# A change to a kernel

A Trainium2 kernel in raw Bass. Each change is traced through the code before it is run; then its result is given, and at the end why.

## The inputs

From the reference program:

~~~python
kernel_name = 'mk_adaln_d1_jaxref_r8_4a8789'
_drawn_inputs = setup_inputs
def setup_inputs(seed: int=0):
    np.random.seed(seed)
    _w = jnp.asarray
    def _L0_attn_setup():
        import jax, jax.numpy as jnp
        import numpy as np
        N_HEAD = 16
        key = jax.random.key(seed)
        k1, k2, k3 = jax.random.split(key, 3)
        B, T, C = (4, 256, 256)
        x = jax.random.normal(k1, (B, T, C), dtype=jnp.float32)
        w_attn = jax.random.normal(k2, (C, 3 * C), dtype=jnp.float32) * (1.0 / np.sqrt(C))
        b_attn = jnp.zeros((3 * C,), dtype=jnp.float32)
        w_proj = jax.random.normal(k3, (C, C), dtype=jnp.float32) * (1.0 / np.sqrt(C))
        b_proj = jnp.zeros((C,), dtype=jnp.float32)
        return {'x': x, 'w_attn': w_attn, 'b_attn': b_attn, 'w_proj': w_proj, 'b_proj': b_proj}
    _L0_attn_in = _L0_attn_setup()
    def _L0_ffn_setup():
        import jax, jax.numpy as jnp
        import numpy as np
        GROUP_SIZE = 64
        def ternary_quant(w_fp32, g=GROUP_SIZE):
            w = w_fp32.astype(jnp.bfloat16)
            w_g = w.reshape(-1, g)
            scale = jnp.clip(jnp.mean(jnp.abs(w_g), axis=-1, keepdims=True), 1e-08, None)
            q = jnp.clip(jnp.round(w_g / scale), -1, 1)
            w_hat = (q * scale).reshape(w.shape)
            return w + jax.lax.stop_gradient(w_hat - w)
        def rms_norm(x):
            eps = jnp.finfo(x.dtype).eps.astype(jnp.float32)
            xf = x.astype(jnp.float32)
            inv = jax.lax.rsqrt(jnp.mean(xf * xf, axis=-1, keepdims=True) + eps)
            return (xf * inv).astype(x.dtype)
        key = jax.random.key(seed)
        k1, k2, k3 = jax.random.split(key, 3)
        B, S, D = (2, 256, 256)
        H = 4 * D
        x = jax.random.normal(k1, (B, S, D), dtype=jnp.float32).astype(jnp.bfloat16)
        w_gate_up = jax.random.normal(k2, (2 * H, D), dtype=jnp.float32) * 0.02
        w_proj = jax.random.normal(k3, (D, H), dtype=jnp.float32) * 0.02
        return {'x': x, 'w_gate_up': w_gate_up, 'w_proj': w_proj}
    _L0_ffn_in = _L0_ffn_setup()
    _L0_c = _w((lambda *s: np.random.randn(*s).astype(np.float32) * 0.05)(4, 256))
    _L0_wmod = _w((lambda *s: np.random.randn(*s).astype(np.float32) * 0.05)(256, 6 * 256) * 256 ** (-0.5))
    _d = {'L0_attn_x': _L0_attn_in['x'], 'L0_attn_w_attn': _L0_attn_in['w_attn'], 'L0_attn_b_attn': _L0_attn_in['b_attn'], 'L0_attn_w_proj': _L0_attn_in['w_proj'], 'L0_attn_b_proj': _L0_attn_in['b_proj'], 'L0_ffn_w_gate_up': _L0_ffn_in['w_gate_up'], 'L0_ffn_w_proj': _L0_ffn_in['w_proj'], 'L0_c': _L0_c, 'L0_wmod': _L0_wmod}
    _x0 = _d['L0_attn_x']
    _d['L0_attn_x'] = jax.random.normal(jax.random.fold_in(jax.random.key(seed), 1), (4, 256, 256), dtype=_x0.dtype)
    del _x0
    return _d
def setup_inputs(seed=0):
    import zlib
    import numpy as np
    out = dict(_drawn_inputs(seed))
    spreads = {'L0_attn_b_attn': (0.0, 0.293), 'L0_attn_b_proj': (0.0, 0.303)}
    factors = {}
    for name, (base, spread) in spreads.items():
        noise = np.random.default_rng([zlib.crc32(name.encode()), seed]).standard_normal(out[name].shape)
        drawn = base * np.exp(spread * noise) if base else spread * noise
        out[name] = jnp.asarray(drawn.astype(out[name].dtype))
    for name, factor in factors.items():
        out[name] = (out[name] * factor).astype(out[name].dtype)
    return out
~~~

## The kernel

This version passes the check below. Parts that the changes do not touch are left out, as marked.

~~~python
from contextlib import ExitStack
import concourse.bass as bass
from concourse import mybir
F32 = mybir.dt.float32
F32R = mybir.dt.float32r
BF16 = mybir.dt.bfloat16
U16 = mybir.dt.uint16
ALU = mybir.AluOpType
ACT = mybir.ActivationFunctionType
AX = mybir.AxisListType
P = 128
LN_EPS = 1e-5
RMS_EPS = 2.0 ** -23
GROUP = 64
MASKED = -1e30
TERMS = [(0, 0), (0, 1), (0, 2), (1, 0), (1, 1), (2, 0)]
SHIFT_PARTS = 2
def adaln_block(nc, x, w_attn, b_attn, w_proj, b_proj, w_gate_up, w_down, c, wmod, out):
    B, T, C = x.shape
    H = 16
    D = C // H
    CT = C // P
    QB = T // P
    HID = w_down.shape[1]
    HT = HID // P
    GT = 2 * HT
    HU = 4
    NU = H // HU
    UW = HU * 3 * P
    SCALE = float(D) ** -0.5
    KS = len(TERMS) * D
    KX = KS + SHIFT_PARTS
    scratch = nc.dram_tensor("qk_parts", (2, 3, 2, C, T), BF16, kind="Internal").ap()
    ctx = ExitStack()
    with ctx:
        def sb(name, shape, dt=F32):
            return ctx.enter_context(nc.sbuf_tensor(name, shape, dt))
        def sem(name):
# ... lines 39 to 45 stand in the diff
        bqk = sb("bqk", [P, 2 * CT])
# ... lines 47 to 76 stand in the diff
        vareps = sb("vareps", [P, QB])
        rstd = sb("rstd", [P, QB])
# ... lines 79 to 121 stand in the diff
        wT_done, wT_ready = sem("wT_done"), sem("wT_ready")
        var_ready, rstd_ready, xn_ready, xnT_done, h_ready = (
            sem("var_ready"), sem("rstd_ready"), sem("xn_ready"), sem("xnT_done"), sem("h_ready"))
        qkv_done, qk_ready, v_ready, part_ready, parts_out, stack_in = (
            sem("qkv_done"), sem("qk_ready"), sem("v_ready"), sem("part_ready"), sem("parts_out"), sem("stack_in"))
        scores_done, max_ready, maxT_done, shift_ready, shift_in = (
            sem("scores_done"), sem("max_ready"), sem("maxT_done"), sem("shift_ready"), sem("shift_in"))
        st_done, probs_ready, pv_done, y_ready, proj_done, x1_ready, xr_ready = (
            sem("st_done"), sem("probs_ready"), sem("pv_done"), sem("y_ready"), sem("proj_done"), sem("x1_ready"), sem("xr_ready"))
        var2_ready, rstd2_ready, xn2_ready, xn2T_done, h2_ready, h2lo_ready = (
            sem("var2_ready"), sem("rstd2_ready"), sem("xn2_ready"), sem("xn2T_done"), sem("h2_ready"), sem("h2lo_ready"))
        gu_done, silu_ready, hid_ready, sq_ready, down_done, ss_done, ms_ready, rinv_ready, out_ready, out_sent = (
            sem("gu_done"), sem("silu_ready"), sem("hid_ready"), sem("sq_ready"), sem("down_done"), sem("ss_done"),
            sem("ms_ready"), sem("rinv_ready"), sem("out_ready"), sem("out_sent"))
        QCH = 3
        QW = NQ // QCH
        QG = QW // GROUP
# ... lines 139 to 148 stand in the diff
                    sp.wait_ge(part_ready, 3 * b + i + 1)
                    if b >= 2 and i == 0:
                        sp.wait_ge(stack_in, 16 * 2 * len(TERMS) * (b - 1))
# ... lines 152 to 161 stand in the diff
                                     scratch[b % 2, part, qk].rearrange("(h d) n -> d h n", d=D)).then_inc(stack_in, 16)
            def send_shift(b):
                sp.wait_ge(shift_ready, 2 * (b + 1))
                for i in range(SHIFT_PARTS):
                    sp.dma_start(qst[b % 2][KS + i:KS + i + 1, :, :], mparts[:, i, :]).then_inc(shift_in, 16)
            def send_out(b):
# ... lines 168 to 177 stand in the diff
        def _(pool):
            steps = [0]
            def link(ins):
                steps[0] += 1
                ins.then_inc(pool_step, 1)
                pool.wait_ge(pool_step, steps[0])
            nc.gpsimd.memset(ident[:, :], 0.0).then_inc(pool_step, 1)
            nc.gpsimd.memset(ident16[:, :], 0.0).then_inc(pool_step, 1)
# ... lines 186 to 193 stand in the diff
            nc.gpsimd.affine_select(out=maskq[:, :, :], in_=maskq[:, :, :], compare_op=ALU.is_ge, fill=MASKED, base=0,
                                    pattern=[[0, HU], [-1, P]], channel_multiplier=1).then_inc(const_ready, 1)
            nc.gpsimd.affine_select(out=maskk[:, :, :], in_=maskk[:, :, :], compare_op=ALU.is_ge, fill=MASKED, base=0,
                                    pattern=[[0, HU], [1, P]], channel_multiplier=-1).then_inc(const_ready, 1)
            for a in range(2):
# ... lines 199 to 210 stand in the diff
            def residual(b):
                pool.wait_ge(gate_ready, b + 1)
                if b == 0:
                    pool.wait_ge(bias_in, 48)
                if b >= 1:
                    pool.wait_ge(x1_ready, b)
# ... lines 217 to 236 stand in the diff
            act.dma_start(c_sb[:, :], c).then_inc(c_in, 16)
            act.dma_start(wmod_sb[:, :, :], wmod.rearrange("(t p) n -> p t n", p=P)).then_inc(wmod_in, 16)
            act.dma_start(bqk_rows[:, :], b_attn[0:2 * C].rearrange("(t p) -> t p", p=P)).then_inc(bias_in, 16)
            act.dma_start(bv[:, :], b_attn[2 * C:3 * C].unsqueeze(0).to_broadcast([P, C])).then_inc(bias_in, 16)
# ... lines 241 to 247 left out
            def modulated(b, src, scale, shift, outs, done, waits):
                for s, n in waits:
                    act.wait_ge(s, n)
                for t in range(CT):
                    for o in outs:
# ... lines 253 to 258 stand in the diff
                    waits.append((modc_ready, 1))
# ... lines 260 to 267 stand in the diff
                    act.wait_ge(qkv_done, 3 * b + s + 1)
                    for t in range(CT):
                        nc.scalar.activation(qk32[:, 2 * s + t, :], U[0][:, s, t * T:(t + 1) * T], ACT.Identity,
                                             bias=bqk[:, 2 * s + t:2 * s + t + 1]).then_inc(qk_ready, 1)
# ... lines 272 to 278 left out
            def ffn(b):
                waits = [(xn2T_done, b + 1)]
                if b >= 1:
                    waits.append((gu_done, (HT // 2) * b))
                    waits.append((h2lo_ready, b))
                modulated(b, X[1], 6, 4, (h2, h2p[:, 0, :, :]), h2_ready, waits)
                for u in range(HT // 2):
                    act.wait_ge(gu_done, (HT // 2) * b + u + 1)
                    n = (HT // 2) * b + u
                    if n >= 2:
                        act.wait_ge(hid_ready, n - 1)
                    nc.scalar.activation(sg[:, u % 2, :], U[u % 2][:, 0, :], ACT.Silu).then_inc(silu_ready, 1)
                for u in range(HT // 2):
# ... lines 292 to 317 stand in the diff
            steps = [0]
            def link(ins):
                steps[0] += 1
                ins.then_inc(dve_step, 1)
                dve.wait_ge(dve_step, steps[0])
# ... lines 323 to 336 left out
            def modulation():
# ... lines 338 to 342 left out
                for j in (2, 6):
                    last = nc.vector.tensor_scalar_add(modc[:, j:j + 2, :], modc[:, j:j + 2, :], 1.0)
                    if j == 2:
# ... lines 346 to 367 stand in the diff
                    mv = wmask[:, cols].rearrange("p (g n) -> p g n", n=GROUP)
                    link(nc.vector.tensor_scalar(wmask[:, cols].bitcast(U16), wb[:, cols].bitcast(U16), 0x7FFF, None,
                                                 ALU.bitwise_and))
                    link(nc.vector.tensor_reduce(wabs[:, gs], mv, axis=AX.X, op=ALU.add))
                    link(nc.vector.tensor_scalar_mul(wmean[:, gs], wabs[:, gs], 1.0 / GROUP))
                    link(nc.vector.tensor_scalar_max(wscale[:, gs], wmean[:, gs], 1e-8))
                    link(nc.vector.tensor_scalar_mul(wthr[:, gs], wscale[:, gs], 257.0 / 512.0))
                    nc.vector.tensor_tensor(mv, mv, wthr[:, gs].unsqueeze(2).to_broadcast([P, QG, GROUP]),
                                            ALU.is_gt).then_inc(wmask_ready, 1)
            def ternary_end():
                for i in range(QCH):
# ... lines 379 to 404 stand in the diff
                    dst = vz[b % 2][:, kb, :, :].rearrange("p (j a) n -> p j (a n)", a=2)
                    src = U[0][:, 2, kb * C:(kb + 1) * C].rearrange("p (j a n) -> p j a n", a=2, n=D)
                    bias = bv[:, :].rearrange("p (j a n) -> p j a n", a=2, n=D)
                    for a in range(2):
                        nc.vector.tensor_tensor(dst[:, :, 48 * a:48 * a + D], src[:, :, a, :], bias[:, :, a, :],
                                                ALU.add).then_inc(v_ready, 1)
            def parts(b):
                dve.wait_ge(qk_ready, 4 * (b + 1))
                if b >= 1:
# ... lines 414 to 425 stand in the diff
                    hs = slice(HU * u, HU * u + HU)
                    nc.vector.tensor_reduce(nmax[:, 1, hs], U[u % 2][:, 0:2, :].rearrange("p a (h n) -> p (a h) n", n=T),
                                            axis=AX.X, op=ALU.max, negate=True).then_inc(max_ready, 1)
                    nc.vector.tensor_reduce(nmax[:, 0, hs], U[u % 2][:, 2, :].rearrange("p (h n) -> p h n", n=P),
                                            axis=AX.X, op=ALU.max, negate=True).then_inc(max_ready, 1)
            def shifts(b):
                dve.wait_ge(maxT_done, b + 1)
                if b >= 1:
                    dve.wait_ge(shift_in, 32 * b)
                nc.vector.tensor_copy(mparts[:, 0, :], X[1][0:H, 0:T]).then_inc(shift_ready, 1)
                dve.wait_ge(shift_ready, 2 * b + 1)
                nc.vector.tensor_tensor(mparts[:, 1, :], X[1][0:H, 0:T], mparts[:, 0, :], ALU.subtract).then_inc(shift_ready, 1)
            def attention(b):
# ... lines 439 to 450 left out
                dve.wait_ge(dve_step, steps[0])
                dve.wait_ge(xr_ready, QB * (b + 1))
                if b >= 1:
# ... lines 454 to 461 stand in the diff
                for u in range(HT // 2):
                    dve.wait_ge(silu_ready, (HT // 2) * b + u + 1)
# ... lines 464 to 468 left out
            def output(b):
# ... lines 470 to 477 left out
                dve.wait_ge(dve_step, steps[0])
                if b >= 1:
                    dve.wait_ge(out_sent, 16 * b)
# ... lines 481 to 506 stand in the diff
                pe.wait_ge(bias_in, 48)
                last = nc.tensor.transpose(X[0][:, CT * B:CT * B + 2 * CT], bqk_rows[:, :], ident[0:2 * CT, 0:2 * CT])
                last.then_inc(csilT_ready, 1)
                pe.wait_ge(csT_ready, 2)
                pe.wait_ge(wmod_in, 16)
                for n, j in enumerate((0, 1, 3, 4)):
                    for t in range(CT):
                        o = X[1][:, (2 * n + t) * B:(2 * n + t + 1) * B]
                        for k in range(CT):
                            last = mm(o, wmod_sb[:, k, j * C + t * P:j * C + (t + 1) * P], csT[:, k, :],
# ... lines 517 to 531 stand in the diff
                        last = nc.tensor.transpose(dst[:, t * T + q * P:t * T + (q + 1) * P],
                                                   xn[:, q, t * P:(t + 1) * P], ident[:, :])
# ... lines 534 to 548 stand in the diff
                            last = mm(U[0][:, s, t * T:(t + 1) * T], wat[:, k, s * C + t * P:s * C + (t + 1) * P],
                                      hT[:, k, :], start=(k == 0), stop=(k == CT - 1))
                    last.then_inc(qkv_done, 1)
                for q in range(QB):
                    for k in range(CT):
                        last = mm(U[0][:, 2, q * C:(q + 1) * C], hT[:, k, q * P:(q + 1) * P], wat[:, k, 2 * C:3 * C],
                                  start=(k == 0), stop=(k == CT - 1))
                last.then_inc(qkv_done, 1)
# ... lines 557 to 568 stand in the diff
                    for i in range(2):
                        for a in range(2):
# ... lines 571 to 575 left out
                    for a in range(HU):
                        h = HU * u + a
                        mm(U[u % 2][:, 2, a * P:(a + 1) * P], q_[0:KS, h, 0:P], k_[0:KS, h, 0:P],
# ... lines 579 to 596 stand in the diff
                    for i in range(2):
                        for a in range(2):
# ... lines 599 to 603 left out
                    for a in range(HU):
                        h = HU * u + a
                        mm(U[u % 2][:, 2, a * P:(a + 1) * P], k_[0:KX, h, P:T], q_[0:KX, h, P:T],
# ... lines 607 to 617 stand in the diff
                    for den in range(2):
                        for a in range(2):
                            for kb in range(QB):
# ... lines 621 to 634 left out
                for q in range(QB):
                    for k in range(CT):
# ... lines 637 to 649 stand in the diff
                        for i in range(2):
                            col = g * HID + (2 * u + i) * P
                            for n in range(2 * CT):
# ... lines 653 to 664 stand in the diff
                        last = mm(X[1][:, q:q + 1], hsq[:, i, q * P:(q + 1) * P], onescol[:, :],
# ... lines 666 to 672 stand in the diff
                    for i in range(4):
                        if n < GT * CT // 4:
                            t, g = n // (GT // 4), 4 * (n % (GT // 4)) + i
                            src = g * C + t * P
                            if g < GT:
                                pe.wait_ge(wq_ready, 1 if g < GT // 2 else 2)
                        else:
                            g = 2 * (n - GT * CT // 4) + i // 2
# ... lines 681 to 699 stand in the diff
    import numpy as np
    import concourse.bacc as bacc
# ... lines 702 to 705 left out
    for name in INS:
        a = np.ascontiguousarray(inputs[name])
        arrays[f"in_{name}"] = a
        args.append(nc.dram_tensor(f"in_{name}", a.shape, mb.dt.from_np(a.dtype), kind="ExternalInput").ap())
    shape = arrays["in_L0_attn_x"].shape
    args.append(nc.dram_tensor("out_x", shape, mb.dt.float32, kind="ExternalOutput").ap())
# ... lines 712 to 714 left out
~~~

## The check

Each version is built for the chip and then run in the instruction-level simulator with its race detector on. The run must end, and the outputs must be finite and agree with the reference within bounds. A version can fail by a data race, a semaphore race, a deadlock, NaN or inf, wrong values, a read of memory that it has not written, or a refusal by the build. The simulator fills memory that was never written with NaN and refuses most reads of bytes that still belong to an earlier tile.

## Change 1, to the kernel above

~~~diff
--- before.py
+++ after.py
@@ -39,7 +39,6 @@
             return ctx.enter_context(nc.semaphore(name))
         xs = sb("xs", [P, B, QB, C])
         c_sb = sb("c_sb", [B, C])
-        wmod_sb = sb("wmod_sb", [P, CT, 6 * C])
         wat = sb("wat", [P, CT, 3 * C])
         wpr = sb("wpr", [P, CT, C])
         bqk_rows = sb("bqk_rows", [2 * CT, P])
@@ -47,30 +46,24 @@
         bv = sb("bv", [P, C])
         bpr = sb("bpr", [P, C])
         NQ = GT * C + CT * HID
-        wraw = sb("wraw", [P, NQ])
-        wb = sb("wb", [P, NQ], BF16)
+        wguT = sb("wguT", [P, CT, 2 * HID], F32R)
+        wdnT = sb("wdnT", [P, HT, C], F32R)
         wabs = sb("wabs", [P, NQ // GROUP])
         wmean = sb("wmean", [P, NQ // GROUP], BF16)
         wscale = sb("wscale", [P, NQ // GROUP], BF16)
         wthr = sb("wthr", [P, NQ // GROUP])
-        wsign = sb("wsign", [P, NQ], BF16)
         wmask = sb("wmask", [P, NQ], BF16)
-        wmag = sb("wmag", [P, NQ], BF16)
-        wguT = sb("wguT", [P, CT, 2 * HID], F32R)
-        wdnT = sb("wdnT", [P, HT, C])
         ident = sb("ident", [P, P])
         ident16 = sb("ident16", [P, P], BF16)
         maskq = sb("maskq", [P, HU, P], BF16)
         maskk = sb("maskk", [P, HU, P], BF16)
         onesz = sb("onesz", [P, 2, 32])
         onescol = sb("onescol", [P, 1])
+        pick = sb("pick", [B, B, P])
         expo = sb("expo", [P, QB])
         csil = c_sb
         csT = sb("csT", [P, CT, B])
-        csB = sb("csB", [P, CT, B, P])
         modc = sb("modc", [P, 8, B])
-        graw = sb("graw", [P, 2, C])
-        gsgn = sb("gsgn", [P, 2, C])
         gate = sb("gate", [P, B, 2, C])
         bnst = sb("bnst", [P, QB, 6])
         stat = sb("stat", [P, QB, 2])
@@ -79,43 +72,51 @@
         xn = sb("xn", [P, QB, C])
         hT = sb("hT", [P, CT, T])
         qk32 = sb("qk32", [P, 2 * CT, T])
-        qkr = sb("qkr", [P, 2 * CT, T])
         qkp = sb("qkp", [P, 3, 2 * CT, T], BF16)
-        qst = [sb("qst0", [KX, H, T], BF16),
-               wmod_sb[0:KX, :, :].rearrange("p t n -> p (t n)")[:, 0:H * T // 2].bitcast(BF16).rearrange("p (h n) -> p h n", n=T)]
+        qst = [sb("qst0", [KX, H, T], BF16)]
         kst = [sb(f"kst{i}", [KX, H, T], BF16) for i in range(2)]
         vz = [sb(f"vz{i}", [P, QB, H, 32]) for i in range(2)]
         nmax = sb("nmax", [P, QB, H])
         mparts = sb("mparts", [H, SHIFT_PARTS, T], BF16)
-        probs = wraw[:, :].rearrange("p (u n) -> p u n", n=UW)
         rden = sb("rden", [P, T])
-        yT = gsgn
-        xr = graw
+        yT = sb("yT", [P, CT, T])
         gb_ = sb("gb_", [P, C])
-        csB_flat = csB[:, :, :, :].rearrange("p t b n -> p (t b n)")
-        att = csB_flat[:, 0:QB * C].rearrange("p (q c) -> p q c", c=C)
-        x1 = csB_flat[:, QB * C:2 * QB * C].rearrange("p (q c) -> p q c", c=C)
-        h2 = wb[:, 0:2 * CT * T].bitcast(F32).rearrange("p (t n) -> p t n", n=T)
-        sg = wb[:, 2 * CT * T:2 * CT * T + 8 * T].bitcast(F32).rearrange("p (a n) -> p a n", a=2)
-        h2p = sb("h2p", [P, 2, CT, T], F32R)
-        hb = wsign[:, 0:2 * HT * T].bitcast(F32).rearrange("p (h n) -> p h n", n=T)
-        hsq = wmask[:, 0:2 * HT * T].bitcast(F32).rearrange("p (h n) -> p h n", n=T)
+        xr = sb("xr", [P, QB, C])
+        att = sb("att", [P, QB, C])
+        x1 = sb("x1", [P, QB, C])
+        h2 = sb("h2", [P, CT, T])
+        sg = sb("sg", [P, 2, 2 * T])
         ms = sb("ms", [P, QB])
         rinv = sb("rinv", [P, QB])
         od = att
         ob = sb("ob", [P, QB, C])
+        with ExitStack() as start:
+            def early(name, shape, dt=F32):
+                return start.enter_context(nc.sbuf_tensor(name, shape, dt))
+            wraw = early("wraw", [P, NQ])
+            wb = early("wb", [P, NQ], BF16)
+            wsign = early("wsign", [P, NQ], BF16)
+            wmod_sb = early("wmod_sb", [P, CT, 6 * C])
+            grow = early("grow", [B, 3, 2 * C])
+        probs = sb("probs", [P, NU, UW])
+        hb = sb("hb", [P, HT, T])
+        hsq = sb("hsq", [P, HT, T])
+        hp = sb("hp", [P, 2, HT, T], F32R)
+        h2p = sb("h2p", [P, 2, CT, T], F32R)
+        qst.append(sb("qst1", [KX, H, T], BF16))
         U = [ctx.enter_context(nc.psum_tensor(f"U{i}", [P, 3, 512], F32)) for i in range(2)]
         X = [ctx.enter_context(nc.psum_tensor(f"X{i}", [P, 512], F32)) for i in range(2)]
         x_in = [sem(f"x_in{b}") for b in range(B)]
         c_in, wmod_in, wat_in, wpr_in, bias_in = sem("c_in"), sem("wmod_in"), sem("wat_in"), sem("wpr_in"), sem("bias_in")
         wraw_in = sem("wraw_in")
-        const_ready = sem("const_ready")
+        const_ready, vz_zero, ones_ready = sem("const_ready"), sem("vz_zero"), sem("ones_ready")
+        grow_done, grow_ready, hhi_ready, hlo_ready = sem("grow_done"), sem("grow_ready"), sem("hhi_ready"), sem("hlo_ready")
         pool_step = sem("pool_step")
         act_step = sem("act_step")
         dve_step = sem("dve_step")
-        csil_ready, csilT_ready, csT_ready, csB_ready = sem("csil_ready"), sem("csilT_ready"), sem("csT_ready"), sem("csB_ready")
-        modc_done, modc_ready, graw_done, graw_ready, gate_ready = (
-            sem("modc_done"), sem("modc_ready"), sem("graw_done"), sem("graw_ready"), sem("gate_ready"))
+        csil_ready, csilT_ready, csT_ready = sem("csil_ready"), sem("csilT_ready"), sem("csT_ready")
+        modc_done, modc_ready, gate_done, gate_ready = (
+            sem("modc_done"), sem("modc_ready"), sem("gate_done"), sem("gate_ready"))
         wb_ready, wscale_ready, wmask_ready, wsign_ready, wmag_ready, wq_ready = (
             sem("wb_ready"), sem("wscale_ready"), sem("wmask_ready"), sem("wsign_ready"), sem("wmag_ready"), sem("wq_ready"))
         whs_ready = sem("whs_ready")
@@ -139,10 +140,10 @@
         block = ctx.enter_context(nc.Block())
         @block.sync
         def _(sp):
-            for b in range(B):
+            sp.dma_start(xs[:, 0, :, :], x[0].rearrange("(q p) c -> p q c", p=P)).then_inc(x_in[0], 16)
+            sp.dma_start(wat[:, :, :], w_attn.rearrange("(t p) n -> p t n", p=P)).then_inc(wat_in, 16)
+            for b in range(1, B):
                 sp.dma_start(xs[:, b, :, :], x[b].rearrange("(q p) c -> p q c", p=P)).then_inc(x_in[b], 16)
-                if b == 0:
-                    sp.dma_start(wat[:, :, :], w_attn.rearrange("(t p) n -> p t n", p=P)).then_inc(wat_in, 16)
             sp.dma_start(wpr[:, :, :], w_proj.rearrange("(t p) n -> p t n", p=P)).then_inc(wpr_in, 16)
             def send_parts(b):
                 for i in range(3):
@@ -152,10 +153,10 @@
                     sp.dma_start(scratch[b % 2, i].rearrange("s (t p) n -> p (s t) n", p=P),
                                  qkp[:, i, :, :]).then_inc(parts_out, 16)
                 sp.wait_ge(parts_out, 48 * (b + 1))
-                if b == 1:
-                    sp.wait_ge(gate_ready, B)
                 if b >= 2:
                     sp.wait_ge(st_done, NU * (b - 1))
+                if b == 1:
+                    sp.wait_ge(gate_done, B)
                 for t, parts in enumerate(TERMS):
                     for stack, qk, part in ((qst, 0, parts[1]), (kst, 1, parts[0])):
                         sp.dma_start(stack[b % 2][t * D:(t + 1) * D, :, :],
@@ -168,10 +169,13 @@
                 sp.wait_ge(out_ready, b + 1)
                 sp.dma_start(out[b].rearrange("(q p) c -> p q c", p=P), ob[:, :, :]).then_inc(out_sent, 16)
             send_parts(0)
+            send_parts(1)
+            send_shift(0)
             for b in range(B):
-                send_shift(b)
+                if b + 2 < B:
+                    send_parts(b + 2)
                 if b + 1 < B:
-                    send_parts(b + 1)
+                    send_shift(b + 1)
                 send_out(b)
             sp.wait_ge(out_sent, 16 * B)
         @block.gpsimd
@@ -186,8 +190,9 @@
             nc.gpsimd.memset(maskq[:, :, :], 0.0).then_inc(pool_step, 1)
             nc.gpsimd.memset(maskk[:, :, :], 0.0).then_inc(pool_step, 1)
             nc.gpsimd.memset(onesz[:, :, :], 0.0).then_inc(pool_step, 1)
-            steps[0] = 5
-            pool.wait_ge(pool_step, 5)
+            nc.gpsimd.memset(pick[:, :, :], 0.0).then_inc(pool_step, 1)
+            steps[0] = 6
+            pool.wait_ge(pool_step, 6)
             for m in (ident, ident16):
                 nc.gpsimd.affine_select(out=m[:, :], in_=m[:, :], compare_op=ALU.not_equal, fill=1.0, base=0,
                                         pattern=[[-1, P]], channel_multiplier=1).then_inc(const_ready, 1)
@@ -199,12 +204,8 @@
                 nc.gpsimd.memset(onesz[:, a, 16 * a:16 * a + 16], 1.0).then_inc(const_ready, 1)
             nc.gpsimd.memset(onescol[:, :], 1.0).then_inc(const_ready, 1)
             nc.gpsimd.memset(expo[:, :], -0.5).then_inc(const_ready, 1)
-            for i in range(2):
-                nc.gpsimd.memset(vz[i][:, :, :, :], 0.0).then_inc(const_ready, 1)
-            pool.wait_ge(const_ready, 10)
-            for i in range(2):
-                nc.gpsimd.memset(kst[i][KS:KX, :, :], 1.0).then_inc(const_ready, 1)
-                pool.wait_ge(const_ready, 11 + i)
+            nc.gpsimd.affine_select(out=pick[:, :, :], in_=pick[:, :, :], compare_op=ALU.not_equal, fill=1.0, base=0,
+                                    pattern=[[-1, B], [0, P]], channel_multiplier=1).then_inc(const_ready, 1)
             def rsqrt(ready, count, out_, in_, done):
                 pool.wait_ge(ready, count)
                 nc.gpsimd.tensor_tensor(out_[:, :], in_[:, :], expo[:, :], ALU.pow).then_inc(done, 1)
@@ -217,20 +218,34 @@
                 link(nc.gpsimd.tensor_tensor(gb_[:, :], gate[:, b, 0, :], bpr[:, :], ALU.mult))
                 for q in range(QB):
                     nc.gpsimd.tensor_tensor(xr[:, q, :], xs[:, b, q, :], gb_[:, :], ALU.add).then_inc(xr_ready, 1)
+            nc.gpsimd.memset(vz[0][:, :, :, :], 0.0).then_inc(vz_zero, 1)
+            pool.wait_ge(const_ready, 9)
             rsqrt(var_ready, 1, rstd, vareps, rstd_ready)
+            nc.gpsimd.memset(vz[1][:, :, :, :], 0.0).then_inc(vz_zero, 1)
+            rsqrt(var_ready, 2, rstd, vareps, rstd_ready)
+            pool.wait_ge(rstd_ready, 2)
+            for i in range(2):
+                nc.gpsimd.memset(kst[i][KS:KX, :, :], 1.0).then_inc(ones_ready, 1)
+                pool.wait_ge(ones_ready, i + 1)
             for i in range(QCH):
                 cols = slice(i * QW, (i + 1) * QW)
                 gs = slice(i * QG, (i + 1) * QG)
                 pool.wait_ge(wmask_ready, i + 1)
-                nc.gpsimd.tensor_tensor(wmag[:, cols].rearrange("p (g n) -> p g n", n=GROUP),
+                nc.gpsimd.tensor_tensor(wmask[:, cols].rearrange("p (g n) -> p g n", n=GROUP),
                                         wmask[:, cols].rearrange("p (g n) -> p g n", n=GROUP),
                                         wscale[:, gs].unsqueeze(2).to_broadcast([P, QG, GROUP]),
                                         ALU.mult).then_inc(wmag_ready, 1)
             for b in range(B):
+                if b + 2 < B:
+                    rsqrt(var_ready, b + 3, rstd, vareps, rstd_ready)
                 residual(b)
-                if b + 1 < B:
-                    rsqrt(var_ready, b + 2, rstd, vareps, rstd_ready)
                 rsqrt(var2_ready, b + 1, rstd, vareps, rstd2_ready)
+                for u in range(HT // 2):
+                    pool.wait_ge(hhi_ready, (HT // 2) * b + u + 1)
+                    if b >= 1 and u == 0:
+                        pool.wait_ge(down_done, b)
+                    nc.gpsimd.tensor_tensor(hp[:, 1, 2 * u:2 * u + 2, :], hb[:, 2 * u:2 * u + 2, :],
+                                            hp[:, 0, 2 * u:2 * u + 2, :].bitcast(F32), ALU.subtract).then_inc(hlo_ready, 1)
                 rsqrt(ms_ready, b + 1, rinv, ms, rinv_ready)
         @block.scalar
         def _(act):
@@ -253,6 +268,11 @@
                         nc.scalar.activation(o[:, t, :], src[:, t * T:(t + 1) * T], ACT.Identity,
                                              scale=modc[:, scale + t, b:b + 1],
                                              bias=modc[:, shift + t, b:b + 1]).then_inc(done, 1)
+            def gates():
+                for b in range(B):
+                    act.wait_ge(gate_done, b + 1)
+                    nc.scalar.activation(gate[:, b, :, :].rearrange("p a n -> p (a n)"), U[1][:, b % 3, :],
+                                         ACT.Copy).then_inc(gate_ready, 1)
             def qkv(b):
                 waits = [(xnT_done, b + 1)]
                 if b == 0:
@@ -260,8 +280,6 @@
                 else:
                     waits.append((qkv_done, 3 * b))
                 modulated(b, X[0], 2, 0, (hT,), h_ready, waits)
-                if b == 0:
-                    act.wait_ge(bias_in, 48)
                 if b >= 1:
                     act.wait_ge(part_ready, 3 * b)
                 for s in range(2):
@@ -292,26 +310,40 @@
                     act.wait_ge(hid_ready, (HT // 2) * b + u + 1)
                     if b >= 1 and u == 0:
                         act.wait_ge(ss_done, b)
+                    nc.scalar.activation(hp[:, 0, 2 * u:2 * u + 2, :], hb[:, 2 * u:2 * u + 2, :], ACT.Copy).then_inc(hhi_ready, 1)
                     nc.scalar.activation(hsq[:, 2 * u:2 * u + 2, :], hb[:, 2 * u:2 * u + 2, :], ACT.Square).then_inc(sq_ready, 1)
             def cast_weights():
                 act.wait_ge(wraw_in, 32)
                 for i in range(QCH):
                     cols = slice(i * QW, (i + 1) * QW)
                     nc.scalar.activation(wb[:, cols], wraw[:, cols], ACT.Copy).then_inc(wb_ready, 1)
+            def weight_signs():
                 for i in range(QCH):
                     cols = slice(i * QW, (i + 1) * QW)
                     act.wait_ge(wb_ready, i + 1)
                     nc.scalar.activation(wsign[:, cols], wb[:, cols], ACT.Sign).then_inc(wsign_ready, 1)
-            act.wait_ge(csT_ready, 2)
-            for t in range(CT):
-                nc.scalar.activation(csB[:, t, :, :], csT[:, t, :].unsqueeze(2).to_broadcast([P, B, P]),
-                                     ACT.Copy).then_inc(csB_ready, 1)
+            def weights():
+                for n in range(NQ // 512):
+                    act.wait_ge(wT_done, n + 1)
+                    src = X[n % 2][:, 0:256].bitcast(BF16)
+                    if n < GT * CT // 4:
+                        t, g = n // (GT // 4), n % (GT // 4)
+                        nc.scalar.activation(wguT[:, t, g * 512:(g + 1) * 512], src, ACT.Copy).then_inc(wT_ready, 1)
+                    else:
+                        g = n - GT * CT // 4
+                        nc.scalar.activation(wdnT[:, 2 * g:2 * g + 2, :], src.rearrange("p (a n) -> p a n", n=C),
+                                             ACT.Copy).then_inc(wT_ready, 1)
             qkv(0)
+            gates()
             cast_weights()
+            qkv(1)
+            weight_signs()
             for b in range(B):
-                if b + 1 < B:
-                    qkv(b + 1)
                 probabilities(b)
+                if b + 2 < B:
+                    qkv(b + 2)
+                if b == 0:
+                    weights()
                 ffn(b)
         @block.vector
         def _(dve):
@@ -346,22 +378,14 @@
                         link(last)
                 last.then_inc(modc_ready, 1)
             def gates():
-                for b in range(B):
-                    dve.wait_ge(graw_done, b + 1)
-                    if b >= 1:
-                        dve.wait_ge(gate_ready, b)
-                    g2 = graw[:, :, :].rearrange("p a n -> p (a n)")
-                    s2 = gsgn[:, :, :].rearrange("p a n -> p (a n)")
-                    nc.vector.tensor_scalar(s2, U[1][:, b % 2, :], 0.0, 2.0, ALU.is_ge, ALU.mult).then_inc(dve_step, 1)
-                    steps[0] += 1
-                    dve.wait_ge(dve_step, steps[0])
-                    nc.vector.scalar_tensor_tensor(g2, s2, -1.0, U[1][:, b % 2, :], ALU.add, ALU.mult).then_inc(graw_ready, 1)
-                    dve.wait_ge(graw_ready, b + 1)
-                    link(nc.vector.tensor_scalar_max(g2, g2, 0.25))
-                    nc.vector.scalar_tensor_tensor(gate[:, b, :, :].rearrange("p a n -> p (a n)"), s2, -1.0, g2,
-                                                   ALU.add, ALU.mult).then_inc(gate_ready, 1)
-            def ternary():
-                for i in range(QCH):
+                dve.wait_ge(grow_done, 1)
+                sgn, mag, res = grow[:, 0, :], grow[:, 1, :], grow[:, 2, :]
+                link(nc.vector.tensor_scalar(sgn, U[1][0:B, 0, :], 0.0, 2.0, ALU.is_ge, ALU.mult))
+                link(nc.vector.scalar_tensor_tensor(mag, sgn, -1.0, U[1][0:B, 0, :], ALU.add, ALU.mult))
+                link(nc.vector.tensor_scalar_max(mag, mag, 0.25))
+                nc.vector.scalar_tensor_tensor(res, sgn, -1.0, mag, ALU.add, ALU.mult).then_inc(grow_ready, 1)
+            def ternary(chunks):
+                for i in chunks:
                     cols = slice(i * QW, (i + 1) * QW)
                     gs = slice(i * QG, (i + 1) * QG)
                     dve.wait_ge(wb_ready, i + 1)
@@ -379,26 +403,22 @@
                     cols = slice(i * QW, (i + 1) * QW)
                     dve.wait_ge(wsign_ready, i + 1)
                     dve.wait_ge(wmag_ready, i + 1)
-                    link(nc.vector.tensor_tensor(wmag[:, cols], wmag[:, cols], wsign[:, cols], ALU.mult))
-                    link(nc.vector.tensor_tensor(wmag[:, cols], wmag[:, cols], wb[:, cols], ALU.subtract))
-                    nc.vector.tensor_tensor(wmag[:, cols], wmag[:, cols], wb[:, cols], ALU.add).then_inc(wq_ready, 1)
-                for n in range(QW * QCH // 512):
-                    dve.wait_ge(wT_done, n + 1)
-                    src = X[n % 2][:, 0:256].bitcast(BF16)
-                    if n < GT * CT // 4:
-                        t, g = n // (GT // 4), n % (GT // 4)
-                        nc.vector.tensor_copy(wguT[:, t, g * 512:(g + 1) * 512], src).then_inc(wT_ready, 1)
-                    else:
-                        g = n - GT * CT // 4
-                        nc.vector.tensor_copy(wdnT[:, 2 * g:2 * g + 2, :], src.rearrange("p (a n) -> p a n", n=C)).then_inc(wT_ready, 1)
+                    link(nc.vector.tensor_tensor(wmask[:, cols], wmask[:, cols], wsign[:, cols], ALU.mult))
+                    link(nc.vector.tensor_tensor(wmask[:, cols], wmask[:, cols], wb[:, cols], ALU.subtract))
+                    nc.vector.tensor_tensor(wmask[:, cols], wmask[:, cols], wb[:, cols], ALU.add).then_inc(wq_ready, 1)
             def qkv(b):
                 dve.wait_ge(x_in[b], 16)
+                if b >= 1:
+                    dve.wait_ge(xnT_done, b)
+                if b >= 3:
+                    dve.wait_ge(xn2T_done, b - 2)
                 layernorm(xs[:, b, :, :], var_ready, b + 1, rstd_ready, xn_ready)
             def values(b):
                 dve.wait_ge(qkv_done, 3 * b + 3)
                 if b == 0:
                     dve.wait_ge(bias_in, 48)
-                    dve.wait_ge(const_ready, 12)
+                if b <= 1:
+                    dve.wait_ge(vz_zero, b + 1)
                 if b >= 2:
                     dve.wait_ge(pv_done, CT * (b - 1))
                 for kb in range(QB):
@@ -414,12 +434,12 @@
                     dve.wait_ge(parts_out, 48 * b)
                 nc.vector.tensor_copy(qkp[:, 0, :, :], qk32[:, :, :]).then_inc(part_ready, 1)
                 dve.wait_ge(part_ready, 3 * b + 1)
-                link(nc.vector.tensor_tensor(qkr[:, :, :], qk32[:, :, :], qkp[:, 0, :, :], ALU.subtract))
-                nc.vector.tensor_copy(qkp[:, 1, :, :], qkr[:, :, :]).then_inc(part_ready, 1)
+                link(nc.vector.tensor_tensor(qk32[:, :, :], qk32[:, :, :], qkp[:, 0, :, :], ALU.subtract))
+                nc.vector.tensor_copy(qkp[:, 1, :, :], qk32[:, :, :]).then_inc(part_ready, 1)
                 dve.wait_ge(part_ready, 3 * b + 2)
-                nc.vector.tensor_tensor(qkp[:, 2, :, :], qkr[:, :, :], qkp[:, 1, :, :], ALU.subtract).then_inc(part_ready, 1)
-            def maxima(b):
-                for u in range(NU):
+                nc.vector.tensor_tensor(qkp[:, 2, :, :], qk32[:, :, :], qkp[:, 1, :, :], ALU.subtract).then_inc(part_ready, 1)
+            def maxima(b, units):
+                for u in units:
                     dve.wait_ge(scores_done, NU * b + u + 1)
                     if b >= 1 and u == 0:
                         dve.wait_ge(maxT_done, b)
@@ -454,8 +474,9 @@
                     dve.wait_ge(out_ready, b)
                 nc.vector.tensor_tensor(x1[:, :, :], att[:, :, :], xr[:, :, :], ALU.add).then_inc(x1_ready, 1)
                 dve.wait_ge(x1_ready, b + 1)
-                dve.wait_ge(xnT_done, min(b + 2, B))
+                dve.wait_ge(xnT_done, min(b + 3, B))
                 layernorm(x1, var2_ready, b + 1, rstd2_ready, xn2_ready)
+            def h2_low(b):
                 dve.wait_ge(h2_ready, 2 * CT * (b + 1))
                 nc.vector.tensor_tensor(h2p[:, 1, :, :], h2[:, :, :], h2p[:, 0, :, :].bitcast(F32), ALU.subtract).then_inc(h2lo_ready, 1)
             def hidden(b):
@@ -481,26 +502,38 @@
                 nc.vector.tensor_tensor(ob[:, :, :], od[:, :, :], x1[:, :, :], ALU.add).then_inc(out_ready, 1)
             modulation()
             qkv(0)
+            gates()
+            qkv(1)
             values(0)
             parts(0)
-            gates()
-            ternary()
-            ternary_end()
+            ternary([0])
+            values(1)
+            parts(1)
+            maxima(0, range(NU))
+            shifts(0)
+            ternary([1, 2])
             for b in range(B):
-                maxima(b)
-                shifts(b)
+                if b + 2 < B:
+                    qkv(b + 2)
+                    parts(b + 2)
+                if b == 0:
+                    ternary_end()
+                attention(b)
+                if b + 2 < B:
+                    values(b + 2)
                 if b + 1 < B:
-                    qkv(b + 1)
-                    values(b + 1)
-                    parts(b + 1)
-                attention(b)
+                    maxima(b + 1, (0, 1))
+                h2_low(b)
+                if b + 1 < B:
+                    maxima(b + 1, (2, 3))
+                    shifts(b + 1)
                 hidden(b)
                 output(b)
         @block.tensor
         def _(pe):
             mm = nc.tensor.matmul
             def modulation():
-                pe.wait_ge(const_ready, 12)
+                pe.wait_ge(const_ready, 9)
                 pe.wait_ge(csil_ready, 1)
                 for t in range(CT):
                     last = nc.tensor.transpose(X[0][:, t * B:(t + 1) * B], csil[:, t * P:(t + 1) * P], ident[0:B, 0:B])
@@ -517,15 +550,17 @@
                                       start=(k == 0), stop=(k == CT - 1))
                 last.then_inc(modc_done, 1)
             def gates():
-                pe.wait_ge(csB_ready, 2)
+                for n, j in enumerate((2, 5)):
+                    for k in range(CT):
+                        last = mm(U[1][0:B, 0, n * C:(n + 1) * C], csT[:, k, :], wmod_sb[:, k, j * C:(j + 1) * C],
+                                  start=(k == 0), stop=(k == CT - 1))
+                last.then_inc(grow_done, 1)
+            def gate_rows():
+                pe.wait_ge(grow_ready, 1)
                 for b in range(B):
-                    if b >= 2:
-                        pe.wait_ge(gate_ready, b - 1)
-                    for n, j in enumerate((2, 5)):
-                        for k in range(CT):
-                            last = mm(U[1][:, b % 2, n * C:(n + 1) * C], csB[:, k, b, :], wmod_sb[:, k, j * C:(j + 1) * C],
-                                      start=(k == 0), stop=(k == CT - 1))
-                    last.then_inc(graw_done, 1)
+                    if b >= 3:
+                        pe.wait_ge(gate_ready, b - 2)
+                    mm(U[1][:, b % 3, :], pick[:, b, :], grow[:, 2, :], start=True, stop=True).then_inc(gate_done, 1)
             def transposed(dst, done):
                 for t in range(CT):
                     for q in range(QB):
@@ -534,15 +569,19 @@
                 last.then_inc(done, 1)
             def qkv(b):
                 pe.wait_ge(xn_ready, QB * (b + 1))
-                if b >= 1:
-                    pe.wait_ge(down_done, b - 1) if b >= 2 else None
-                    pe.wait_ge(out_ready, b - 1) if b >= 2 else None
+                if b == 1 or b == 2:
+                    pe.wait_ge(h_ready, CT * b)
+                if b >= 3:
+                    pe.wait_ge(out_ready, b - 2)
                 transposed(X[0], xnT_done)
                 pe.wait_ge(h_ready, CT * (b + 1))
                 if b == 0:
                     pe.wait_ge(wat_in, 16)
-                else:
-                    pe.wait_ge(max_ready, 2 * NU * b)
+                if b == 1:
+                    pe.wait_ge(qk_ready, 4)
+                    pe.wait_ge(v_ready, 4)
+                if b >= 2:
+                    pe.wait_ge(probs_ready, NU * (b - 2) + 3)
                 for s in range(2):
                     for t in range(CT):
                         for k in range(CT):
@@ -557,12 +596,12 @@
             def scores(b):
                 q_, k_ = qst[b % 2], kst[b % 2]
                 pe.wait_ge(stack_in, 16 * 2 * len(TERMS) * (b + 1))
-                if b == 0:
-                    pe.wait_ge(qk_ready, 4)
-                    pe.wait_ge(v_ready, 4)
+                pe.wait_ge(qk_ready, 4 * min(b + 2, B))
+                pe.wait_ge(v_ready, 4 * min(b + 2, B))
+                if b == 0:
                     pe.wait_ge(gate_ready, B)
                 else:
-                    pe.wait_ge(hid_ready, (HT // 2) * b)
+                    pe.wait_ge(probs_ready, NU * b)
                 for u in range(NU):
                     if u >= 2:
                         pe.wait_ge(max_ready, 2 * (NU * b + u - 1))
@@ -579,18 +618,21 @@
                            start=(a == 0), stop=False)
                     mm(U[u % 2][:, 2, :], ident16[:, :], maskq[:, :, :].rearrange("p a n -> p (a n)"),
                        start=False, stop=True).then_inc(scores_done, 1)
+            def maxima(b):
                 pe.wait_ge(max_ready, 2 * NU * (b + 1))
                 if b >= 1:
-                    pe.wait_ge(ms_ready, b)
+                    pe.wait_ge(h2_ready, 2 * CT * b)
                 for q in range(QB):
                     last = nc.tensor.transpose(X[1][0:H, q * P:(q + 1) * P], nmax[:, q, :], ident[:, :])
                 last.then_inc(maxT_done, 1)
             def attention(b):
                 q_, k_ = qst[b % 2], kst[b % 2]
                 pe.wait_ge(shift_in, 32 * (b + 1))
-                if b + 1 < B:
-                    pe.wait_ge(qk_ready, 4 * (b + 2))
-                    pe.wait_ge(v_ready, 4 * (b + 2))
+                if b == 0:
+                    pe.wait_ge(ones_ready, 2)
+                    pe.wait_ge(max_ready, 2 * NU)
+                else:
+                    pe.wait_ge(hid_ready, (HT // 2) * b)
                 for u in range(NU):
                     if u >= 2:
                         pe.wait_ge(probs_ready, NU * b + u - 1)
@@ -607,11 +649,14 @@
                            start=(a == 0), stop=False)
                     mm(U[u % 2][:, 2, :], ident16[:, :], maskk[:, :, :].rearrange("p a n -> p (a n)"),
                        start=False, stop=True).then_inc(st_done, 1)
+            def values(b):
                 for t in range(CT):
                     if t == 0 and b >= 1:
                         pe.wait_ge(out_ready, b)
-                    if t == 0 and b + 1 < B:
-                        pe.wait_ge(h_ready, CT * (b + 2))
+                    if t == 0 and b + 2 < B:
+                        pe.wait_ge(h_ready, CT * (b + 3))
+                    if t == 1 and b >= 1:
+                        pe.wait_ge(ms_ready, b)
                     if t == 1:
                         pe.wait_ge(shift_ready, 2 * (b + 1))
                     pe.wait_ge(probs_ready, NU * b + 2 * t + 2)
@@ -637,13 +682,11 @@
                         last = mm(X[0][:, q * C:(q + 1) * C], yT[:, k, q * P:(q + 1) * P], wpr[:, k, :],
                                   start=(k == 0), stop=(k == CT - 1))
                 last.then_inc(proj_done, 1)
-                pe.wait_ge(xn2_ready, QB * (b + 1))
-                transposed(X[1], xn2T_done)
-            def ffn(b):
+            def gate_up(b):
                 pe.wait_ge(h2lo_ready, b + 1)
                 for u in range(HT // 2):
                     if u < 2:
-                        pe.wait_ge(probs_ready, NU * (b + 1))
+                        pe.wait_ge(max_ready, 2 * NU * min(b + 2, B))
                     else:
                         pe.wait_ge(hid_ready, (HT // 2) * b + u - 1)
                     for g in range(2):
@@ -653,12 +696,18 @@
                                 last = mm(U[u % 2][:, g, i * T:(i + 1) * T], wguT[:, n % CT, col:col + P],
                                           h2p[:, n // CT, n % CT, :], start=(n == 0), stop=(n == 2 * CT - 1))
                     last.then_inc(gu_done, 1)
-                pe.wait_ge(hid_ready, (HT // 2) * (b + 1))
+            def down(b):
+                pe.wait_ge(x1_ready, b + 1)
                 for q in range(QB):
                     for i in range(HT):
-                        last = mm(X[0][:, q * C:(q + 1) * C], hb[:, i, q * P:(q + 1) * P], wdnT[:, i, :],
-                                  start=(i == 0), stop=(i == HT - 1))
+                        if q == 0 and i % 2 == 0:
+                            pe.wait_ge(hlo_ready, (HT // 2) * b + i // 2 + 1)
+                        for part in range(2):
+                            last = mm(X[0][:, q * C:(q + 1) * C], hp[:, part, i, q * P:(q + 1) * P], wdnT[:, i, :],
+                                      start=(i == 0 and part == 0), stop=(i == HT - 1 and part == 1))
                 last.then_inc(down_done, 1)
+                if b + 1 < B:
+                    pe.wait_ge(shift_ready, 2 * (b + 2))
                 pe.wait_ge(sq_ready, (HT // 2) * (b + 1))
                 for q in range(QB):
                     for i in range(HT):
@@ -666,7 +715,8 @@
                                   start=(i == 0), stop=(i == HT - 1))
                 last.then_inc(ss_done, 1)
             def weights():
-                pe.wait_ge(h_ready, 2)
+                pe.wait_ge(x1_ready, 1)
+                pe.wait_ge(y_ready, CT)
                 for n in range(NQ // 512):
                     if n >= 2:
                         pe.wait_ge(wT_ready, n - 1)
@@ -681,19 +731,31 @@
                             src = GT * C + (i % 2) * HID + g * P
                             pe.wait_ge(wq_ready, QCH)
                         last = nc.tensor.transpose(X[n % 2][:, 0:256].bitcast(BF16)[:, i * P:(i + 1) * P],
-                                                   wmag[:, src:src + P], ident16[:, :])
+                                                   wmask[:, src:src + P], ident16[:, :])
                     last.then_inc(wT_done, 1)
             modulation()
+            gates()
             qkv(0)
-            gates()
-            weights()
-            pe.wait_ge(wT_ready, NQ // 512)
+            gate_rows()
+            qkv(1)
+            scores(0)
+            maxima(0)
             for b in range(B):
-                scores(b)
+                attention(b)
+                if b + 2 < B:
+                    qkv(b + 2)
+                values(b)
                 if b + 1 < B:
-                    qkv(b + 1)
-                attention(b)
-                ffn(b)
+                    scores(b + 1)
+                if b == 0:
+                    weights()
+                    pe.wait_ge(wT_ready, NQ // 512)
+                pe.wait_ge(xn2_ready, QB * (b + 1))
+                transposed(X[1], xn2T_done)
+                gate_up(b)
+                if b + 1 < B:
+                    maxima(b + 1)
+                down(b)
 INS = ["L0_attn_x", "L0_attn_w_attn", "L0_attn_b_attn", "L0_attn_w_proj", "L0_attn_b_proj",
        "L0_ffn_w_gate_up", "L0_ffn_w_proj", "L0_c", "L0_wmod"]
 def kernel(**inputs):
~~~

### Trace

**Step 1. The hunks, in order.**
- Buffers: `wmod_sb` moves; `wmag`, `csB`, `graw`, `gsgn`, `qkr` go. `yT`, `xr`, `att`, `x1`, `h2`, `sg` become real buffers. `pick`, `grow`, `hp` are new.
- An inner `ExitStack` holds `wraw`, `wb`, `wsign`, `wmod_sb`, `grow`. `probs`, `hb`, `hsq`, `hp`, `h2p`, `qst1` follow its exit.
- Semaphores: `vz_zero`, `ones_ready`, `grow_*`, `gate_done`, `hhi_ready`, `hlo_ready` added.
- SP: `send_parts(1)` before `send_shift(0)`; `send_parts(b + 2)` inside the loop.
- Pool: `pick`, split memsets, `wmask` in place, `hp` low part.
- ACT: `gates`, `weights`, `hp` high part, batch `b + 2` QKV.
- DVE: gates on 4 rows, `maxima` in two halves, `shifts(b + 1)` before `hidden(b)`.
- PE: `gates`/`gate_rows`, `qkv(b + 2)`, `scores(b + 1)` early, `gate_up(b)`, `maxima(b + 1)`, `down(b)`.

**Step 2. Space.** NQ = 16·256 + 2·1024 = 6144. The early group is 24576 + 12288 + 12288 + 12288 + 6144 = 67584 B. The late group is 24576 + 8192 + 8192 + 16384 + 4096 + 8192 = 69632 B.

The persistent buffers: `xs` 8192, `c_sb` 1024, `wat` 6144, `wpr` 2048, biases 2576, `wguT` 16384, `wdnT` 8192, group statistics 1152, `wmask` 12288, constants and `pick` 5132, `csT`/`modc`/`gate` 8352, small statistics about 100, `xn` and `hT` 4096, `qk32` 4096, `qkp` 6144, `qst0` 8192, `kst` 16384, `vz` 8192, `nmax`/`mparts`/`rden` 2176, `yT` 2048, `gb_` 1024, `xr`/`att`/`x1`/`h2` 8192, `sg` 4096, `ob` 2048. That is about 138270 B. With the late group it is about 207900 B against the about 208 KiB that the Trainium skill's SBUF page calls usable. It fits, narrowly.

**Step 3. Do the late buffers overwrite live early data?** If the freed range is reused in order, `probs` covers `wraw`; `hb` and `hsq` cover `wb` and the head of `wsign`; `hp` covers the rest of `wsign` and part of `wmod_sb`; `h2p` covers the rest of `wmod_sb`; `qst1` covers `grow`.
- `probs`: ACT reads `wraw` in `cast_weights` and then waits `act.wait_ge(wb_ready, i + 1)` before any probability.
- `hb`: the last `wb` read increments `wq_ready`. PE waits it in `weights`, ACT waits `wT_done`, and `silu_ready` brings that order to DVE.
- `qst1`: `sp.wait_ge(gate_done, B)` follows every PE read of `grow`.
- `hp`, `h2p`: ACT has passed `gate_done`, hence the PE reads of `wmod_sb`, and the last `wT_done`, hence (by `wq_ready`) DVE's reads of `wsign`.

No overlap is unordered under this layout.

**Step 4. Start-up waits.** `const_ready` counts 2 identities, 2 masks, 2 `onesz`, `onescol`, `expo`, `pick` = 9, matching `pe.wait_ge(const_ready, 9)`. `gate_rows` at b = 3 waits `gate_ready` 1, and ACT supplies it from U[1] bank 0. PE `qkv(1)` waits `h_ready` 4, `qk_ready` 4, `v_ready` 4; DVE runs `qkv(1)`, then `values(0)`, and ACT has done `qkv(0)`. All of these counts are reached.

**Step 5. Can different DMAs meet the `stack_in` wait?** `send_parts(0)` issues 6·2 = 12 DMAs of +16 = 192. `send_parts(1)` waits `part_ready` 4 to 6, `parts_out` 96 and `gate_done` 4. The only `stack_in` wait is under `if b >= 2`. DVE now runs `parts(1)` before `maxima(0, ...)`, so `part_ready` 6 no longer implies that `scores(0)` ran. In the old order `maxima(0)` came first.

Batch 1's twelve DMAs can therefore be issued before PE passes `stack_in >= 192`. The Trainium skill's DMA page says that completion is not FIFO per issuing engine and that in-flight DMAs sharing one semaphore can satisfy a wait early. This is a possible semaphore race.

**Step 6. First loop trip, up to `gate_up(0)`.** PE issues `attention(0)`, `qkv(2)`, `values(0)`, `scores(1)`, `weights()`. `scores(1)` needs `v_ready` 12. DVE reaches `values(2)` after `attention(0)`, whose wait `xnT_done` min(3, 4) = 3 is met by PE `qkv(2)`. Units 2 and 3 of `scores(1)` wait `max_ready` 10 and 12, which `maxima(1, (0, 1))` supplies. `weights()` needs `x1_ready` 1, already given; ACT drains the transposes after its `qkv(2)`. PE then transposes `xn` into X[1], ACT modulates and `h2_low(0)` follows. Progress holds to here.

**Step 7. Does `gate_up(0)` meet `shifts(1)` in a cycle?** HID is 1024, so HT = 8 and HT // 2 = 4.
- PE, `gate_up(0)`: u = 0 and 1 wait `max_ready` 2·4·2 = 16. DVE supplies it by `maxima(1, (2, 3))`, which precedes `shifts(1)`.
- u = 2 waits `pe.wait_ge(hid_ready, (HT // 2) * b + u - 1)` = 1.
- DVE issues in order `h2_low(0)`, `maxima(1, (2, 3))`, `shifts(1)`, `hidden(0)`. The wait in `shifts(1)` is `dve.wait_ge(maxT_done, b + 1)` = 2.
- `maxT_done` is incremented only at the end of PE `maxima(b)`. `maxima(0)` gave 1. `maxima(1)` is called after `gate_up(0)` returns.

So DVE stands in `shifts(1)` for `maxT_done` 2; PE stands at u = 2 for `hid_ready` 1, and its `maxima(1)` lies behind that wait.

**Step 8. Can `hid_ready` come from elsewhere?** The increment itself is among the omitted lines of `hidden`. That function waits `silu_ready` per u, and ACT reads `hb` only after `hid_ready`. The printed Pool code has no such increment, and the omitted ACT lines belong to `probabilities`, before `ffn`. ACT itself waits `hid_ready` 1 at n = 3 and reads `hb` only later. The producer is DVE's `hidden(0)`, behind `shifts(1)`. Each engine's stream passes its waits in program order, so nothing skips ahead. The cycle holds on every schedule.

**Step 9. Remaining places.** `send_shift(2)` follows `send_parts(2)`, which waits `st_done` 4, so the qst0 rows are free. Pool's write of `hp[:, 1]` waits `hhi_ready`, and `down` waits `hlo_ready`. The in-place `wmask` chain goes `wmask_ready`, `wmag_ready`, `wq_ready` in order. `qk32` is reused in place, and ACT waits `part_ready` 3b before rewriting it.

**Step 10. Weighing.** One fault and one doubt stand. The `stack_in` sharing is met earlier in program order but depends on how the detector orders DMAs of one queue. The cycle in steps 7 and 8 is certain: DVE at `maxT_done` 2, PE at `hid_ready` 1. The forecast is a hang in the first loop trip, with a semaphore race on `stack_in` as the main alternative.

Verdict before the run: it deadlocks (chance of passing: 3 in 100).

### Result

The version deadlocked.

~~~text
DeadlockException: Deadlock detected!
simulate(): machine quiescent with 46 timeline(s) still parked — deadlock:
  core 0 I-122: parked on SemWait { wait: SyncWait { sync_type: semaphore, id: 150, ant_name: Some("shift_ready"), wait_mode: sem_ge_imm, wait_value: Some(4), wait_reg: None }, receive_overhead_ns: 0 }
  core 0 I-1473: parked on SemWait { wait: SyncWait { sync_type: semaphore, id: 167, ant_name: Some("hid_ready"), wait_mode: sem_ge_imm, wait_value: Some(1), wait_reg: None }, receive_overhead_ns: 29 }
~~~

## Trying a fix

Steps 7 and 8 found it: the message shows `hid_ready` 1 unmet, and SP's `shift_ready` 4 lies behind it. PE's `maxima(b + 1)` must precede `gate_up(b)`, which keeps the early shifts. For step 5's doubt about `stack_in`, a wait between batches is added too.

~~~diff
--- before.py
+++ after.py
@@ -154,4 +154,6 @@
                                  qkp[:, i, :, :]).then_inc(parts_out, 16)
                 sp.wait_ge(parts_out, 48 * (b + 1))
+                if b >= 1:
+                    sp.wait_ge(stack_in, 16 * 2 * len(TERMS) * b)
                 if b >= 2:
                     sp.wait_ge(st_done, NU * (b - 1))
@@ -753,7 +755,7 @@
                 pe.wait_ge(xn2_ready, QB * (b + 1))
                 transposed(X[1], xn2T_done)
-                gate_up(b)
                 if b + 1 < B:
                     maxima(b + 1)
+                gate_up(b)
                 down(b)
 INS = ["L0_attn_x", "L0_attn_w_attn", "L0_attn_b_attn", "L0_attn_w_proj", "L0_attn_b_proj",
~~~

PE's early `maxima(1)` needs only `max_ready` 16 and `h2_ready` 4, both supplied before `shifts(1)`, so `maxT_done` 2 frees DVE. The added `stack_in` wait of 192 per earlier batch orders later increments after those counted, and those DMAs finish unaided. `gate_up` leaves X[1] alone, and `down` still waits `shift_ready`. Space is unchanged. The remaining risk is a race or a numeric fault in the long part of the run that the hang hid. Chance of passing: 80 in 100.

The patched version passed the check.

The pass confirms that the cycle is gone, by order and not by a loosened wait; the patched version was not run on a chip. "PE's `maxima(b + 1)` must precede `gate_up(b)`" is too strong: it need precede only the `hid_ready` wait at u = 2, and `shifts(b + 1)` after `hidden(b)` would serve too.

## Why change 1 failed

The rule comes from the code: each engine's stream meets its waits in program order, so no wait may need an increment that can come only after something that the waiting engine itself issues later. Here DVE's wait for `maxT_done` 2 in `shifts(1)` needs PE to pass `hid_ready` 1, which DVE raises only in `hidden(0)`, after `shifts(1)`. In the earlier kernel `shifts(b)` followed `output(b - 1)` on DVE, and `scores(b)` followed `ffn(b - 1)` on PE, so no such crossing existed. A chip would hang as well; the Trainium skill's hang page lists an unsatisfiable set of semaphore waits as a cause.

The trace in hindsight. Steps 7 and 8 decided it. Recounted: HT 8, HT // 2 = 4, `max_ready` 16, `stack_in` 192, NQ 6144, early group 67584 B, late group 69632 B all agree with the code. Two details of step 8 need correction. ACT waits `hid_ready` 1 at n = 2, since its wait is `n - 1`; at n = 3 it waits 2. At n = 2 ACT first waits `gu_done` 3, which PE has not raised, so the parked `hid_ready` 1 is PE's. DVE's wait for `maxT_done` 2 is not among the printed lines of the message; it follows from the call order. The omitted ACT lines are also not all of `probabilities`: lines 241 to 247 stand before `modulated`. Neither slip touches the cycle.

Step 5's doubt was about the order of the increments: batch 1's against those that PE's wait for 192 counts. Step 5 names only batches 0 and 1, but the same question arises for batches 2 and 3: `st_done` 4 and 8 come from `attention(0)` and `attention(1)`, before the `stack_in` waits of `scores(1)` and `scores(2)`, and the wait at `i == 0` leaves out the batch just before. The patched version orders them after the counted ones by a `stack_in` wait of its own. The failing run reported no race. Step 2's total is approximate; the build reached the simulator, so space sufficed. Step 3 assumed the allocator's layout. Step 8 took the `hid_ready` increment from omitted lines of `hidden`.

To carry over. When calls are reordered across engine queues, write each engine's new call order side by side and check that no wait inside one call needs an increment that can come, directly or through other calls and engines, only after that call returns.
